# A change to a kernel

A Trainium2 kernel in Tile for eight cores. Each change is traced through the code before it is run; then its result is given, and at the end why.

## The inputs

From the reference program:

~~~python
kernel_name = 'mk_seq_postln_d1_jaxref_r8_f17f9a'
~~~

The reference program's inputs, by name, type and shape, before any split over the cores:

~~~text
L0_attn_x: bfloat16 [1, 1024, 512]
L0_attn_wq: bfloat16 [512, 4096]
L0_attn_wk: bfloat16 [512, 1024]
L0_attn_wv: bfloat16 [512, 1024]
L0_attn_wo: bfloat16 [4096, 512]
L0_ffn_ln_w: bfloat16 [512]
L0_ffn_gate_w: bfloat16 [1792, 512]
L0_ffn_up_w: bfloat16 [1792, 512]
L0_ffn_down_w: bfloat16 [512, 1792]
~~~

## The kernel

This version passes the check below.

~~~python
import numpy as np
import ml_dtypes
import concourse.bass as bass
from concourse import mybir
from concourse.libnrt import PhysicalAddress, get_dma_mask_from_physical
BF = mybir.dt.bfloat16
F32 = mybir.dt.float32
ALU = mybir.AluOpType
ACTF = mybir.ActivationFunctionType
ET = mybir.EngineType
T, HID, HD, NH = 1024, 512, 128, 4
GROUPS = [list(range(8))]
IT = 112
RMS_EPS = 1e-5
LN_EPS = 1e-5
SCALE = float(1.0 / np.sqrt(HD))
RL_LO, RL_HI = float(np.exp(-60.0)), float(np.exp(40.0))
T0 = (5, 0)
NT = (3, 5)
M = (48, 80)
def input_shard_spec():
    c = ("core_a", "core_b", "hbm")
    return {
        "L0_attn_wq": (None, c),
        "L0_attn_wk": (None, c),
        "L0_attn_wv": (None, c),
        "L0_ffn_ln_w": (c,),
        "L0_ffn_gate_w": (None, c),
        "L0_ffn_up_w": (None, c),
        "L0_ffn_down_w": (None, c),
    }
def _rank0(arm):
    k = int(arm) % 128
    for dst in range(k - k % 8, k - k % 8 + 8):
        pa = PhysicalAddress.from_phys(dst, node_id=arm.node_id_4)
        if pa.to_logical() == arm.logical - arm.logical % 8:
            return pa, get_dma_mask_from_physical(k, dst)
def _rope_tables():
    THETA, FACTOR, HI_FF, LO_FF, ORIG_MAX = (500000.0, 8.0, 4.0, 1.0, 1024)
    inv = 1.0 / THETA ** (np.arange(0, HD, 2, dtype=np.float64) / HD)
    wavelen = 2.0 * np.pi / inv
    low_wl = ORIG_MAX / LO_FF
    high_wl = ORIG_MAX / HI_FF
    smooth = (ORIG_MAX / wavelen - LO_FF) / (HI_FF - LO_FF)
    scaled = np.where(wavelen > low_wl, inv / FACTOR, inv)
    mid = (wavelen <= low_wl) & (wavelen >= high_wl)
    scaled = np.where(mid, (1 - smooth) * inv / FACTOR + smooth * inv, scaled)
    inv = scaled.astype(np.float32)
    pos = np.arange(T, dtype=np.float32)
    fr = pos[:, None] * inv[None, :]
    emb = np.concatenate([fr, fr], axis=-1)
    return np.cos(emb).T.copy(), np.sin(emb).T.copy()
def kernel(tc, ins, outs):
    nc = tc.nc
    out = outs[0]
    x = ins["L0_attn_x"]
    cos_np, sin_np = _rope_tables()
    sin_np[64:128] *= -1.0
    tab = nc.inline_tensor(
        np.concatenate([cos_np, sin_np], axis=1).astype(ml_dtypes.bfloat16), name="ropetab"
    )
    with (
        tc.sbuf_pool(name="w", bufs=1) as wp,
        tc.sbuf_pool(name="pt", bufs=4) as pp,
        tc.sbuf_pool(name="tmp", bufs=2) as tp,
        tc.psum_pool(name="ps_s", bufs=2) as ps_s,
        tc.psum_pool(name="ps_o", bufs=2) as ps_o,
        tc.psum_pool(name="ps_m", bufs=2) as ps_m,
    ):
        warm = wp.tile([128, 512], BF, name="warm")
        nc.vector.memset(warm[:], 0.0)
        warm2 = wp.tile([128, 1], BF, name="warm2")
        ident_t = wp.tile([128, 128], BF, name="ident")
        ident = ident_t[:]
        mask_t = wp.tile([128, 128], BF, name="mask")
        mask = mask_t[:]
        x_sb = wp.tile([128, 2880], BF, name="x_sb")
        xs = x_sb[:, 0:2048].rearrange("p (t h) -> p t h", t=4)
        xo = wp.tile([128, 256], BF, name="xo")
        xoT = wp.tile([128, 2, 128], BF, name="xoT")
        wq = wp.tile([128, 4, 512], BF, name="wq")
        wk = wp.tile([128, 4, 128], BF, name="wk")
        wv = wp.tile([128, 4, 128], BF, name="wv")
        wo = wp.tile([128, 32, 512], BF, name="wo")
        tabs = wp.tile([128, 2, T], BF, name="tabs")
        gw = wp.tile([128, 7, 128], BF, name="gw")
        uw = wp.tile([128, 7, 128], BF, name="uw", tag="gu")
        dw = wp.tile([128, 4, 2 * IT], BF, name="dw")
        lnw = wp.tile([128, 1], BF, name="lnw")
        xres = [wp.tile([80, HID], BF, name=f"xres{c}") for c in range(2)]
        z0 = wp.tile([80, HID], BF, name="z0")
        nx0 = wp.tile([128, HID], BF, name="nx0")
        aoT0 = wp.tile([128, 4, 80], BF, name="aoT0")
        nc.gpsimd.memset(ident, 1.0)
        nc.gpsimd.affine_select(
            ident, ident, pattern=[[1, 128]], compare_op=ALU.is_equal, fill=0.0, base=0, channel_multiplier=-1
        )
        nc.gpsimd.memset(mask, 1.0)
        nc.gpsimd.affine_select(
            mask, mask, pattern=[[1, 128]], compare_op=ALU.is_ge, fill=0.0, base=0, channel_multiplier=-1
        )
        slab = wp.tile([128, 2, 7, 128], BF, name="slab")
        wall = wp.tile([128, 8, 1792], BF, name="wall")
        dwall = wp.tile([128, 7, 1024], BF, name="dwall")
        send = [wp.tile([128, NT[c], NH, 128], BF, name=f"send{c}") for c in (0, 1)]
        recv_t = [wp.tile([(128, 80)[c], 8, HID], BF, name=f"recv{c}") for c in (0, 1)]
        recv = [recv_t[c][0 : M[c]] for c in (0, 1)]
        nc.vector.memset(recv_t[0][:], 0.0)
        res = [wp.tile([M[c], HID], BF, name=f"res{c}") for c in range(2)]
        gat_t = wp.tile([128, 7, HID], BF, name="gat")
        gat = [gat_t[80:128], gat_t[0:80]]
        cnt = wp.tile([1, 16], BF, name="cnt")
        cnts = wp.tile([1, 8, 16], BF, name="cnts")
        rls = wp.tile([128, NH, 8], F32, name="rls")
        bad = wp.tile([128, 32], F32, name="bad")
        badc = wp.tile([128, 1], BF, name="badc")
        ones = wp.tile([128, 80], BF, name="ones")
        flag_f = wp.tile([1, 1], F32, name="flag_f")
        flag = wp.tile([1, 1], mybir.dt.int32, name="flag")
        nc.gpsimd.memset(ones[:], 1.0)
        nc.gpsimd.memset(cnt[:], 0.0)
        eps = wp.tile([80, 1], F32, name="eps")
        nc.gpsimd.memset(eps[:], LN_EPS)
        mhalf = wp.tile([80, 1], F32, name="mhalf")
        nc.gpsimd.memset(mhalf[:], -0.5)
        lnwc = wp.tile([128, 1], F32, name="lnwc")
        v1 = wp.tile([128, 8, 129], BF, name="v1")
        nc.gpsimd.memset(v1[:, :, 128:129], 1.0)
        xTa = wp.tile([128, 4, 512], BF, name="xTa")
        xTb = wp.tile([128, 8, 256], BF, name="xTb")
        xTbv = xTb[:].rearrange("p (t a) (j c) -> p t a j c", a=2, j=2)
        kq = wp.tile([128, 1 + NH, T], BF, name="kq")
        aTv = lambda v: v.rearrange("p (k m) -> p k m", k=8)
        xaf, xbf = xTa[:].rearrange("p a b -> p (a b)"), xTb[:].rearrange("p a b -> p (a b)")
        aT = [
            [aTv(xbf[:, 384 * g : 384 * g + 384]) for g in range(4)],
            [aTv(xaf[:, 640 * g : 640 * g + 640]) for g in range(3)] + [aTv(x_sb[:, 2240:2880])],
        ]
        hTs = [x_sb[:, 1120 * c : 1120 * c + 1120].rearrange("p (n m) -> p n m", n=14) for c in (0, 1)]
        dwp = gw[:].rearrange("p a b -> p (a b)").rearrange("p (k n i) -> p k n i", k=4, n=14)
        shared = [xTb[:], wall[:], dwall[:], cnts[:], gat[0], gat[1]] + recv
        cx = {}
        with (
            tc.collective(replica_groups=GROUPS, shared_outs=shared, sems=8) as cc,
            tc.manual_schedule(engines={ET.PE, ET.SP, ET.Activation}),
        ):
            cx["cc"], cx["sems"] = cc, cc.sems
            xv = x[0].rearrange("(t p) h -> p t h", p=128)
            tabv = tab[:, :].rearrange("p (c t) -> p c t", c=2)
            def load_x(eng, t, n=1):
                eng.dma_start(out=xs[:, t : t + n, :], in_=xv[:, t : t + n, :])
            load_x(nc.sync, 0)
            load_x(nc.scalar, 1)
            load_x(nc.sync, 2)
            load_x(nc.scalar, 3)
            def load_w(eng, wt, key, n0, n1):
                eng.dma_start(
                    out=wt[:].rearrange("p (a j) n -> p a j n", a=2)[:, :, :, n0:n1],
                    in_=ins[key].rearrange("(a p j) n -> p a j n", a=2, j=2)[:, :, :, n0:n1],
                )
            load_w(nc.sync, wk, "L0_attn_wk", 0, 128)
            pid = nc.sync.partition_id()
            nc.sync.dma_start(
                out=xo[:],
                in_=x[0, 512:1024]
                .rearrange("(t p) (a c) -> t p a c", p=128, a=2)[bass.ds(pid // 2, 1), :, bass.ds(pid % 2, 1), :]
                .rearrange("t p a c -> p (t a c)"),
            )
            for a in range(2):
                nc.scalar.dma_start(
                    out=wq[:, 2 * a : 2 * a + 2].rearrange("p j n -> p (j n)"),
                    in_=ins["L0_attn_wq"].rearrange("(a p j) n -> a p (j n)", a=2, j=2)[a],
                )
            nc.sync.dma_start(out=tabs[:, :, 0:512], in_=tabv[:, :, 0:512])
            load_w(nc.sync, wv, "L0_attn_wv", 0, 128)
            nc.sync.dma_start(out=tabs[:, :, 512:1024], in_=tabv[:, :, 512:1024])
            def zeros():
                for t in (xres[0], z0, nx0, aoT0):
                    nc.gpsimd.memset(t[:], 0.0)
            def zero_gat():
                for arm in tc.SwitchCoreId([ET.Pool]):
                    if arm.logical % 8:
                        nc.gpsimd.memset(gat_t[:], 0.0)
            def load_gu():
                for b in range(2):
                    nc.sync.dma_start(
                        out=lnw[64 * b : 64 * b + 64, :], in_=ins["L0_ffn_ln_w"].rearrange("(p o) -> p o", o=1)
                    )
                nc.gpsimd.tensor_scalar_mul(lnwc[:], lnw[:], float((1.0 + RMS_EPS) ** -0.5))
                for wt, key in ((gw, "L0_ffn_gate_w"), (uw, "L0_ffn_up_w")):
                    nc.sync.dma_start(
                        out=wt[:].rearrange("p j c -> p (j c)"),
                        in_=ins[key].rearrange("(p n) h -> p (n h)", p=128),
                    )
            def load_dw():
                nc.sync.dma_start(out=dw[:], in_=ins["L0_ffn_down_w"].rearrange("(k p) n -> p k n", p=128))
            def load_rest():
                xr = x[0].rearrange("(m r) h -> m r h", r=8)
                for c in (1, 0):
                    nc.sync.dma_start(
                        out=xres[c][0 : M[c]],
                        in_=xr[16 * T0[c] : 16 * T0[c] + M[c], bass.ds(pid, 1), :].rearrange("m r h -> m (r h)"),
                    )
                wov = ins["L0_attn_wo"].rearrange("(k p) n -> p k n", p=128)
                for i in range(2):
                    nc.sync.dma_start(out=wo[:, 16 * i : 16 * i + 16], in_=wov[:, 16 * i : 16 * i + 16])
            nc.scalar.activation(warm2[:], warm[:, 0:1], ACTF.Exp)
            pw = ps_m.tile([128, 512], F32, name="psm")
            for _ in range(4):
                nc.tensor.matmul(pw[:], warm[:, 0:128], warm[:], start=True, stop=True)
            st = {}
            def xtr(t):
                pool, name = ((ps_s, "pss"), (ps_m, "psm"))[t // 2]
                pt = pool.tile([128, 4, 128], BF, name=name)
                for k in range(4):
                    c = 256 * (k // 2)
                    nc.tensor.transpose(pt[:, k, :], xs[:, t, c + k % 2 : c + 256 : 2], ident)
                nc.vector.tensor_copy(xTa[:, :, bass.ts(t, 128)], pt[:])
            def share_x():
                pt = ps_s.tile([128, 2, 128], BF, name="pss")
                for j in range(2):
                    nc.tensor.transpose(pt[:, j, :], xo[:, j:256:2], ident)
                nc.scalar.copy(xoT[:], pt[:])
                nc.scalar.copy(lnw[:], xoT[:, 0, 0:1])
                cc, sem = cx["cc"], cx["sems"][7]
                inc = cc.remote_dma_broadcast_einops(
                    xTb[:], xoT[:].rearrange("p j c -> p (j c)"), remote_sem=sem, repeat="R p f -> S p R f"
                )
                cc.wait_inc(sem, inc, acquire=[xTb[:]])
            def proj_rope(units, psum, pool_t1=False, defer=False, own=False):
                pool, name = psum
                raw, t1, t2 = (
                    tp.tile([128, 1, 512], BF, name=n + "o", bufs=1) if own else tp.tile([128, 2, 512], BF, name=n)
                    for n in ("raw", "t1", "t2")
                )
                for b, (ii, hf) in enumerate(units):
                    ps = pool.tile([128, 512], F32, name=name)
                    n = 256 if (ii, hf) == (0, 0) else 512
                    for o in range(0, 512, n):
                        for k in range(4):
                            w = wk[:, k, :] if ii == 0 else wq[:, k, 128 * ii - 128 : 128 * ii]
                            if hf:
                                nc.tensor.matmul(
                                    ps[:].rearrange("p (t c) -> p t c", t=4), w, xTbv[:, :, k // 2, k % 2, :],
                                    start=k == 0, stop=k == 3,
                                )
                            else:
                                nc.tensor.matmul(
                                    ps[:, o : o + n], w, xTa[:, k, o : o + n], start=k == 0, stop=k == 3
                                )
                    if (ii, hf) == (1, 0):
                        share_x()
                    cos, sin = (tabs[:, a, bass.ts(hf, 512)] for a in range(2))
                    nc.scalar.copy(raw[:, b], ps[:])
                    (nc.gpsimd if pool_t1 else nc.vector).tensor_mul(t1[:, b], raw[:, b], cos)
                    def rest(b=b, ii=ii, hf=hf, sin=sin):
                        nc.vector.tensor_mul(t2[0:64, b], raw[64:128, b], sin[64:128])
                        nc.vector.tensor_mul(t2[64:128, b], raw[0:64, b], sin[0:64])
                        nc.vector.tensor_add(kq[:, ii, bass.ts(hf, 512)], t1[:, b], t2[:, b])
                    if not (defer and b == len(units) - 1):
                        rest()
                return rest
            def vproj(g):
                pv = ps_m.tile([128, 4, 128], F32, name="psm")
                for t in range(4):
                    for k in range(4):
                        nc.tensor.matmul(
                            pv[:, t, :], xTbv[:, t, k // 2, k % 2, :] if g else xTa[:, k, bass.ts(t, 128)], wv[:, k, :], start=k == 0, stop=k == 3
                        )
                nc.scalar.copy(v1[:, 4 * g : 4 * g + 4, 0:128], pv[:])
            def slab_gu(wi, wt):
                pt = ps_m.tile([128, 7, 128], BF, name="psm")
                for j in range(7):
                    nc.tensor.transpose(pt[:, j, :], wt[:, j, :], ident)
                nc.vector.tensor_scalar(slab[:, wi], pt[:], lnwc[:], None, op0=ALU.mult)
            def permute_d():
                nc.vector.tensor_copy(dwp.rearrange("p k n i -> p k i n"), dw[:].rearrange("p k (i n) -> p k i n", n=14))
            def slab_d():
                dslab = wp.tile([IT, 1024], BF, name="dslab", tag="gu")
                pt = ps_m.tile([IT, 2, 512], BF, name="psm")
                for a in range(2):
                    for k in range(4):
                        nc.tensor.transpose(
                            pt[:, a, bass.ts(k, 128)],
                            dwp[:, k, 7 * a : 7 * a + 7, :].rearrange("p n i -> p (n i)"), ident,
                        )
                nc.vector.tensor_copy(dslab[:], pt[:].rearrange("p a b -> p (a b)"))
                return dslab
            def gather(dst, src, sem):
                cc = cx["cc"]
                inc = cc.remote_dma_broadcast_einops(
                    dst, src.rearrange_multi_partition("(n i) c -> n i c", i=16), remote_sem=sem,
                    repeat="R n i c -> S (R i) n c",
                )
                cc.wait_inc(sem, inc, acquire=[dst])
            PLAN = {
                1: (
                    ([(0, 0, 0, 0, 4), (1, 0, 1, 1, 3)], (0, 4, 2)),
                    (
                        [(0, 0, 2, 2, 2), (0, 2, 3, 3, 1), (0, 3, 0, 4, 1)]
                        + [(1, 0, 4, 4, 1), (1, 1, 1, 4, 1), (1, 2, 2, 4, 1), (1, 3, 3, 4, 1)],
                        (0, 2, 3),
                    ),
                ),
                0: (
                    ([(0, 0, 0, 5, 3), (1, 0, 1, 5, 3)], None),
                    ([(0, 0, 2, 5, 3), (1, 0, 3, 5, 3)], None),
                    ([(0, 0, 4, 5, 3), (1, 0, 5, 5, 3)], (3, 1, 1)),
                    ([(0, 0, 6, 6, 2), (0, 2, 7, 7, 1)], (0, 2, 2)),
                ),
            }
            def s_group(c, h, g):
                if g == 0:
                    st[c, h] = dict(P=pp.tile([128, 2816], BF, name="P"), at={}, tot=0)
                d = st[c, h]
                blocks, diag = PLAN[c][g]
                ps = ps_s.tile([128, 2, 512], F32, name="pss")
                n0 = sum(b[4] for b in blocks if b[0] == 0)
                n1 = sum(b[4] for b in blocks if b[0] == 1)
                for bank, o, j, t, n in blocks:
                    nc.tensor.matmul(
                        ps[:, bank, 128 * o : 128 * (o + n)], kq[:, 0, bass.ts(j, 128)],
                        kq[:, 1 + h, 128 * t : 128 * (t + n)], start=True, stop=True,
                    )
                    for i in range(n):
                        d["at"][j, t + i] = d["tot"] + 128 * (n0 * bank + o + i)
                dst = d["P"][:, d["tot"] : d["tot"] + 128 * (n0 + n1)]
                if n0 == n1:
                    dst, src = dst.rearrange("p (b q) -> p b q", b=2), ps[:, :, 0 : 128 * n0]
                else:
                    src = ps[:].rearrange("p a b -> p (a b)")[:, 0 : 128 * (n0 + n1)]
                nc.scalar.activation(dst, src, ACTF.Exp, scale=SCALE)
                if diag:
                    o, step, n = diag
                    o = d["tot"] + 128 * o
                    blk = d["P"][:, o : o + 128 * step * n].rearrange("p (b q) -> p b q", b=n)[:, :, 0:128]
                    nc.vector.tensor_mul(blk, blk, mask.unsqueeze(1).to_broadcast([128, n, 128]))
                d["tot"] += 128 * (n0 + n1)
            def av(c, h, ts, psum=(ps_o, "pso")):
                d = st[c, h]
                n, t0 = len(ts), ts[0]
                po = psum[0].tile([128, 3, 129], F32, name=psum[1])
                for i, ti in enumerate(ts):
                    t = T0[c] + ti
                    for j in range(t + 1):
                        o = d["at"][j, t]
                        nc.tensor.matmul(po[:, i, :], d["P"][:, o : o + 128], v1[:, j, :], start=j == 0, stop=j == t)
                rl = rls[:, h, T0[c] + t0 : T0[c] + t0 + n]
                nc.vector.reciprocal(rl, po[:, 0:n, 128])
                nc.vector.tensor_mul(
                    send[c][:, t0 : t0 + n, h, :], po[:, 0:n, 0:128], rl.unsqueeze(2).to_broadcast([128, n, 128])
                )
            def exchange(c):
                cc, sem = cx["cc"], cx["sems"][1 + c]
                inc = cc.remote_dma_broadcast_einops(
                    recv[c], send[c][:].rearrange("p t h d -> p t (h d)"), remote_sem=sem,
                    rearrange="R (a S) t c -> S (t a) R c",
                )
                cc.wait_inc(sem, inc, acquire=[recv[c]])
            def ln_stats(halves, m):
                s6 = tp.tile([80, 2, 6], F32, name="s6")
                for i in range(2):
                    nc.vector.bn_stats(s6[0:m, i], halves[i])
                mv = tp.tile([80, 2], F32, name="mv")
                nc.vector.bn_aggr(mv[0:m], s6[0:m])
                return mv
            def ln_scale(mv, m, rms, pool_nb=False):
                rs = tp.tile([80, 1], F32, name=f"rs{rms}")
                eps = LN_EPS * RMS_EPS / (1.0 + RMS_EPS) if rms else LN_EPS
                vv = tp.tile([80, 1], F32, name=f"vv{rms}")
                nc.vector.tensor_scalar_add(vv[0:m], mv[0:m, 1:2], eps)
                nc.gpsimd.tensor_tensor(rs[0:m], vv[0:m], mhalf[0:m], op=ALU.pow)
                nb = tp.tile([80, 1], F32, name=f"nb{rms}")
                if pool_nb:
                    nc.gpsimd.tensor_scalar(nb[0:m], rs[0:m], mv[0:m, 0:1], -1.0, op0=ALU.mult, op1=ALU.mult)
                else:
                    nc.vector.scalar_tensor_tensor(
                        nb[0:m], rs[0:m], -1.0, mv[0:m, 0:1], op0=ALU.mult, op1=ALU.mult
                    )
                return rs, nb
            def ln_apply(dst, halves, mv, rs, nb, m, both, perm=False):
                for i in (1, 0):
                    d, src = dst[:, bass.ts(i, 256)], halves[i]
                    if perm:
                        d = dst.rearrange("m (k x) -> m k x", k=4)[:, :, 64 * i : 64 * i + 64]
                        d = d.rearrange("m k (r i) -> m k r i", r=4)
                        src = src.rearrange("m (r k i) -> m k r i", k=4, r=4)
                    if i == 0 and both:
                        nc.vector.tensor_scalar(d, src, mv[0:m, 0:1], rs[0:m], op0=ALU.subtract, op1=ALU.mult)
                    else:
                        nc.scalar.activation(d, src, ACTF.Identity, scale=rs[0:m], bias=nb[0:m])
            fs = [{}, {}]
            def tr(c, g, psum=(ps_m, "psm"), copy=nc.vector.tensor_copy):
                m = M[c]
                pt = psum[0].tile([128, 8, m], BF, name=psum[1])
                for i in range(8):
                    k = 8 * g + i
                    nc.tensor.transpose(
                        pt[:, i, :], recv_t[c][:, k // 4, bass.ts(k % 4, 128)], ident[0 : (128, 80)[c], 0:m]
                    )
                copy(aT[c][g], pt[:])
            def oproj(c, g, part=False, ks=range(8)):
                m = M[c]
                if g == 0 and "py" not in fs[c]:
                    fs[c]["py"] = ps_m.tile([128, 4, 128], F32, name="psm")
                    for hc in range(4):
                        nc.tensor.matmul(
                            fs[c]["py"][:, hc, 0:m], xres[c][:, bass.ts(hc, 128)], ident[0:80, 0:m], start=hc == 0,
                            stop=False, skip_group_check=True,
                        )
                    if part:
                        return
                py = fs[c]["py"]
                for k in [8 * g + k for k in ks]:
                    for hc in range(4):
                        nc.tensor.matmul(
                            py[:, hc, 0:m], wo[:, k, bass.ts(hc, 128)], aT[c][g][:, k % 8, :], start=False,
                            stop=k == 31 and hc == 3, skip_group_check=True,
                        )
                if g == 3:
                    yT = aoT0 if c == 0 else tp.tile([128, 4, 80], BF, name="aoT", bufs=1)
                    for b in (0, 2) if c == 1 else (0,):
                        e = b + 2 if c == 1 else 4
                        nc.vector.tensor_copy(yT[:, b:e, 0:m], py[:, b:e, 0:m])
                    fs[c]["aoT"] = yT
            def transpose_rows(halves, yT, m):
                for i in range(len(halves)):
                    for b in range(2):
                        nc.tensor.matmul(
                            halves[i][:, bass.ts(b, 128)], yT[:, 2 * i + b, 0:m], ident, start=b == 0, stop=b == 1,
                            skip_group_check=True,
                        )
            def resid(c):
                m = M[c]
                tiles = [ps_o.tile([128, 256], F32, name="pso")[:] for i in range(2)]
                transpose_rows([t[0:80] for t in tiles], fs[c]["aoT"], 80)
                halves = [t[0:m] for t in tiles]
                mv = ln_stats(halves, m)
                fs[c].update(halves=halves, mv=mv)
                scale(c, "rms")
            def scale(c, what):
                fs[c][what] = ln_scale(fs[c]["mv"], M[c], int(what == "rms"), True)
            def apply(c, what):
                m, f = M[c], fs[c]
                t = {"z": z0, "nx": nx0}[what] if c == 0 else tp.tile([80, HID], BF, name=what, bufs=1)
                rs, nb = f["rms" if what == "nx" else "ln"]
                ln_apply(t[0:m], f["halves"], f["mv"], rs, nb, m, what == "nx", what == "nx")
                f[what] = t
            def nxtr(c):
                m = M[c]
                K = (128, 80)[c]
                pt = ps_m.tile([128, 4, 128], BF, name="psm")
                for k in range(4):
                    nc.tensor.transpose(pt[:, k, 0:m], fs[c]["nx"][0:K, bass.ts(k, 128)], ident[0:K, 0:m])
                nxT = tp.tile([128, 4, 80], BF, name="nxT")
                nc.vector.tensor_copy(nxT[:, :, 0:m], pt[:, :, 0:m])
                fs[c]["nxT"] = nxT
                fs[c]["hT"] = hTs[c]
            def gateup(c, q):
                m = M[c]
                n = min(4, 14 - 4 * q)
                nxT, hT = fs[c]["nxT"], fs[c]["hT"]
                if c == 1:
                    pg_t = ps_s.tile([128, 2, 512], F32, name="pss")
                else:
                    pool, name = ((ps_s, "pss"), (ps_o, "pso"))[q // 2]
                    pg_t = pool.tile([128, 2, 192], F32, name=name)
                for i in range(n):
                    for w in range(2):
                        for k in range(4):
                            b, o = (4 * q + i) % 2, 896 * w + 128 * ((4 * q + i) // 2)
                            nc.tensor.matmul(
                                pg_t[:, w, i * m : i * m + m], wall[:, 4 * b + k, o : o + 128], nxT[:, k, 0:m],
                                start=k == 0, stop=k == 3,
                            )
                g, u = pg_t[:, 0, 0 : n * m], pg_t[:, 1, 0 : n * m]
                th = tp.tile([128, 320], F32, name="th", bufs=4)
                nc.scalar.activation(th[:, 0 : n * m], g, ACTF.Silu)
                nc.vector.tensor_mul(
                    hT[:, 4 * q : 4 * q + n, 0:m],
                    th[:, 0 : n * m].rearrange("p (a b) -> p a b", a=n),
                    u.rearrange("p (a b) -> p a b", a=n),
                )
            def down(c, f, ns=range(14), hcs=None):
                m = M[c]
                cols = range(4) if f is None else (2 * f, 2 * f + 1)
                hcs = hcs or cols
                if ns[0] == 0:
                    pool, name = ((ps_s, "pss"), (ps_m, "psm"))[c]
                    pd_t = pool.tile([128, 4, 128], F32, name=name)
                    fs[c]["pd", f] = pd = {hc: pd_t[:, i, 0:m] for i, hc in enumerate(cols)}
                    if f == 1:
                        pd[3] = ps_o.tile([128, 128], F32, name="pso")[:, 0:m]
                    fs[c]["pd_t", f] = pd_t
                    for hc in cols:
                        nc.tensor.matmul(
                            pd[hc], fs[c]["z"][0:80, bass.ts(hc, 128)], ident[0:80, 0:m],
                            start=f == 1 or hc == cols[0], stop=False, skip_group_check=True,
                        )
                pd = fs[c]["pd", f]
                for n in ns:
                    for hc in hcs:
                        o = 512 * (n // 7) + 128 * hc
                        nc.tensor.matmul(
                            pd[hc], dwall[:, n % 7, o : o + 128], fs[c]["hT"][:, n, 0:m],
                            start=False, stop=n == 13 and (f == 1 or hc == cols[-1]), skip_group_check=True,
                        )
                if ns[-1] == 13:
                    if ("yT", f) not in fs[c] or hcs[0] == cols[0]:
                        fs[c]["yT", f] = tp.tile(
                            [128, len(cols), 80 if f is None else m], BF, name="yT" if f is None else f"yT{f}", bufs=1
                        )
                    yT = fs[c]["yT", f]
                    if f == 1:
                        nc.vector.tensor_copy(yT[:, hcs[0] - 2, 0:m], pd[hcs[0]])
                    else:
                        nc.vector.tensor_copy(yT[:, :, 0:m], fs[c]["pd_t", f][:, 0 : len(cols), 0:m])
            def back(c):
                m = M[c]
                halves = fs[c]["out"] = []
                for i in range(2):
                    pf_t = ps_m.tile([128, 256], F32, name="psm")
                    halves.append(pf_t[0:m, :])
                transpose_rows(halves, fs[c]["yT", None], m)
                fs[c]["mv"] = ln_stats(halves, m)
            def back_half(c, f):
                m = M[c]
                if f == 0:
                    fs[c].update(out=[], s6=tp.tile([80, 2, 6], F32, name="s6"))
                pool, name = ((ps_o, "pso"), (ps_m, "psm"))[f]
                pf_t = pool.tile([128, 256], F32, name=name)
                pf = pf_t[0:m, :]
                fs[c]["out"].append(pf)
                transpose_rows([pf], fs[c]["yT", f], m)
                s6 = fs[c]["s6"]
                nc.vector.bn_stats(s6[0:m, f], pf)
                if f == 1:
                    mv = tp.tile([80, 2], F32, name="mv")
                    nc.vector.bn_aggr(mv[0:m], s6[0:m])
                    fs[c]["mv"] = mv
            def finish(c, scale=None):
                m, mv, halves = M[c], fs[c]["mv"], fs[c]["out"]
                if c == 1:
                    rs, nb = scale or ln_scale(mv, m, 0)
                else:
                    rs = tp.tile([80, 1], F32, name="rs0")
                    nc.scalar.activation(rs[0:m], mv[0:m, 1:2], ACTF.Sqrt, bias=eps[0:m])
                    nc.vector.reciprocal(rs[0:m], rs[0:m])
                    nb = tp.tile([80, 1], F32, name="nb0")
                    nc.vector.scalar_tensor_tensor(
                        nb[0:m], rs[0:m], -1.0, mv[0:m, 0:1], op0=ALU.mult, op1=ALU.mult
                    )
                ln_apply(res[c][:, 0:HID], halves, mv, rs, nb, m, True)
                cc, sem = cx["cc"], cx["sems"][3 + c]
                for arm in tc.SwitchCoreId([ET.Pool]):
                    pa, mask = _rank0(arm)
                    r = arm.logical % 8
                    if r:
                        cc.remote_dma(
                            gat[c][:, r - 1, :], res[c][:], remote_sem=sem, pid=pa.pnc, routing_id=pa.rid,
                            dma_engine_mask=mask,
                        )
                    else:
                        chip = int(arm) % 128 - int(arm) % 8
                        me = int(arm) % 128
                        inc = sum(
                            get_dma_mask_from_physical(k, me).bit_count() for k in range(chip, chip + 8) if k != me
                        )
                        cc.wait_inc(sem, inc, acquire=[gat[c]])
            def store(c):
                ov = out[0].rearrange("(m r) h -> m r h", r=8)
                ov = ov[16 * T0[c] : 16 * T0[c] + M[c]]
                nc.sync.dma_start(out=ov[:, 0, :], in_=res[c][:])
                nc.sync.dma_start(out=ov[:, 1:8, :], in_=gat[c])
            def count_bad():
                r = rls[:].rearrange("p a b -> p (a b)")
                nc.vector.tensor_scalar(bad[:], r, RL_LO, None, op0=ALU.is_ge)
                nc.vector.scalar_tensor_tensor(bad[:], r, RL_HI, bad[:], op0=ALU.is_le, op1=ALU.mult)
                nc.vector.tensor_scalar(bad[:], bad[:], -1.0, 1.0, op0=ALU.mult, op1=ALU.add)
                with nc.allow_low_precision("a count: only whether it is zero matters"):
                    nc.vector.tensor_reduce(badc[:], bad[:], op=ALU.add, axis=mybir.AxisListType.X)
            def share_bad():
                pb = ps_o.tile([80, 1], F32, name="pso")
                nc.tensor.matmul(pb[:], ones[:], badc[:], start=True, stop=True)
                nc.vector.tensor_copy(cnt[:, 0:1], pb[0:1])
                cc, sem = cx["cc"], cx["sems"][6]
                inc = cc.remote_dma_broadcast_einops(cnts[:], cnt[:], remote_sem=sem, repeat="R p c -> S p R c")
                cc.wait_inc(sem, inc, acquire=[cnts[:]])
            def any_bad():
                nc.vector.tensor_reduce(
                    flag_f[:], cnts[:, :, 0:1], op=ALU.add, axis=mybir.AxisListType.XY
                )
                nc.vector.tensor_scalar(flag_f[:], flag_f[:], 0.5, None, op0=ALU.is_ge)
                nc.vector.tensor_copy(flag[:], flag_f[:])
            def safe_attention(c, h):
                for ti in range(NT[c]):
                    t = T0[c] + ti
                    w = 128 * (t + 1)
                    ps = ps_s.tile([128, 2, 512], F32, name="pss")
                    for b in range((w + 511) // 512):
                        n = min(512, w - 512 * b)
                        nc.tensor.matmul(
                            ps[:, b, 0:n], kq[:, 1 + h, bass.ts(t, 128)], kq[:, 0, 512 * b : 512 * b + n],
                            start=True, stop=True,
                        )
                    sc = wq[:].rearrange("p a b -> p (a b)").bitcast(F32)
                    nc.scalar.copy(sc[:, 0:w], ps[:].rearrange("p a b -> p (a b)")[:, 0:w])
                    nc.gpsimd.affine_select(
                        sc[:, 128 * t : w], sc[:, 128 * t : w], pattern=[[-1, 128]], compare_op=ALU.is_ge,
                        fill=-3e38, base=0, channel_multiplier=1,
                    )
                    mx = tp.tile([128, 1], F32, name="mx")
                    nc.vector.tensor_reduce(mx[:], sc[:, 0:w], op=ALU.max, axis=mybir.AxisListType.X)
                    nc.vector.tensor_scalar_mul(mx[:], mx[:], -SCALE)
                    P = pp.tile([128, 2816], BF, name="P")
                    l = tp.tile([128, 1], F32, name="l")
                    nc.scalar.activation(
                        P[:, 0:w], sc[:, 0:w], ACTF.Exp, scale=SCALE, bias=mx[:], accum_out=l[:]
                    )
                    nc.vector.reciprocal(l[:], l[:])
                    nc.vector.tensor_scalar_mul(P[:, 0:w], P[:, 0:w], l[:])
                    pt = ps_m.tile([128, T], BF, name="psm")
                    for j in range(t + 1):
                        nc.tensor.transpose(pt[:, bass.ts(j, 128)], P[:, bass.ts(j, 128)], ident)
                    nc.vector.tensor_copy(P[:, 1024 : 1024 + w], pt[:, 0:w])
                    po = ps_o.tile([128, 128], F32, name="pso")
                    for j in range(t + 1):
                        nc.tensor.matmul(
                            po[:], P[:, 1024 + 128 * j : 1152 + 128 * j], v1[:, j, 0:128], start=j == 0, stop=j == t
                        )
                    nc.scalar.copy(send[c][:, ti, h, :], po[:])
            for t in range(4):
                xtr(t)
            O, Mm, S = (ps_o, "pso"), (ps_m, "psm"), (ps_s, "pss")
            proj_rope(((0, 0), (1, 0)), O)
            proj_rope(((2, 0), (3, 0)), Mm)
            zeros()
            load_gu()
            load_dw()
            vproj(0)
            rope4 = proj_rope(((4, 0),), O, True, True, True)
            s_group(1, 0, 0)
            load_rest()
            proj_rope(((0, 1), (1, 1)), O, True)
            s_group(1, 1, 0)
            proj_rope(((2, 1), (3, 1)), Mm, True)
            s_group(1, 2, 0)
            rope4()
            rope4 = proj_rope(((4, 1),), O, True, True, True)
            s_group(1, 0, 1)
            av(1, 0, (0, 1))
            vproj(1)
            s_group(1, 3, 0)
            av(1, 1, (0, 1))
            rope4()
            s_group(1, 1, 1)
            av(1, 2, (0, 1), Mm)
            av(1, 0, (2, 3, 4))
            s_group(1, 2, 1)
            av(1, 3, (0, 1), Mm)
            av(1, 1, (2, 3, 4))
            s_group(1, 3, 1)
            s_group(0, 0, 0)
            av(1, 2, (2, 3, 4))
            s_group(0, 0, 1)
            av(1, 3, (2, 3, 4))
            exchange(1)
            s_group(0, 0, 2)
            slab_gu(0, gw)
            permute_d()
            s_group(0, 0, 3)
            slab_gu(1, uw)
            gather(wall[:], slab[:].rearrange("p w j c -> p (w j c)"), cx["sems"][0])
            zero_gat()
            fill = {
                (1, 0): [(tr, 0)], (1, 1): [(tr, 1)], (1, 2): [(oproj, 0)], (1, 3): [(tr, 2)],
                (2, 1): [(tr, 3)],
            }
            for h in range(NH - 1):
                for g in range(4):
                    s_group(0, h + 1, g)
                    if g == 1:
                        av(0, h, (0, 1))
                    if g == 3:
                        av(0, h, (2,))
                    for f, a in fill.get((h, g), ()):
                        f(1, a)
                    if (h, g) == (0, 3):
                        dslab = slab_d()
            nc.scalar.activation(warm2[:], st[0, 3]["P"][:, 2687:2688], ACTF.Silu)
            oproj(1, 1, ks=range(3))
            av(0, 3, (0, 1))
            av(0, 3, (2,))
            exchange(0)
            with tc.manual_schedule(engines={ET.DVE, ET.Pool}):
                count_bad()
                oproj(1, 1, ks=range(3, 8))
                oproj(1, 2)
                share_bad()
                gather(dwall[:], dslab[:], cx["sems"][5])
                oproj(1, 3)
                tr(0, 0, S, nc.scalar.copy)
                tr(0, 1, S, nc.scalar.copy)
                oproj(0, 0, True)
                resid(1)
                oproj(0, 0)
                tr(0, 2, S)
                tr(0, 3, S)
                apply(1, "nx")
                scale(1, "ln")
                apply(1, "z")
                oproj(0, 1)
                oproj(0, 2)
                nxtr(1)
                oproj(0, 3)
                gateup(1, 0)
                resid(0)
                scale(0, "ln")
                gateup(1, 1)
                apply(0, "nx")
                gateup(1, 2)
                gateup(1, 3)
                apply(0, "z")
                down(1, None, range(7))
                nxtr(0)
                down(1, None, range(7, 14))
                gateup(0, 0)
                back(1)
                gateup(0, 1)
                fin = ln_scale(fs[1]["mv"], M[1], 0, True)
                gateup(0, 2)
                gateup(0, 3)
                finish(1, fin)
                nc.scalar.activation(warm2[:], warm[:, 0:1], ACTF.Sqrt)
                down(0, 0, range(8))
                down(0, 1, range(4))
                down(0, 0, range(8, 14))
                down(0, 1, range(4, 14), (2,))
                down(0, 1, range(4, 14), (3,))
                back_half(0, 0)
                back_half(0, 1)
                finish(0)
            any_bad()
            store(1)
            store(0)
        redo = nc.values_load(flag[:], min_val=0, max_val=1)
        with tc.If(redo != 0):
            with tc.collective(replica_groups=GROUPS, shared_outs=shared[4:], sems=4) as cc:
                cx["cc"], cx["sems"] = cc, [None] + list(cc.sems)
                for c in (1, 0):
                    for h in range(NH):
                        safe_attention(c, h)
                    exchange(c)
                for c in (1, 0):
                    fs[c].pop("py")
                    for g in range(4):
                        tr(c, g, S)
                        oproj(c, g)
                    resid(c)
                    scale(c, "ln")
                    apply(c, "nx")
                    apply(c, "z")
                    nxtr(c)
                    for q in range(4):
                        gateup(c, q)
                    down(c, None)
                    back(c)
                    finish(c)
                    store(c)
~~~

## The check

Each version is built for the chip and then run in the instruction-level simulator with its race detector on. The run must end, and the outputs must be finite and agree with the reference within bounds. A version can fail by a data race, a semaphore race, a deadlock, NaN or inf, wrong values, a read of memory that it has not written, or a refusal by the build. The simulator fills memory that was never written with NaN and refuses most reads of bytes that still belong to an earlier tile. Tile gives a tile its slot at its first write; tiles of one tag take their slots in the order in which the code first writes them, while other ready work may be reordered; a deadlock over slots is found when the kernel is built.

## Change 1, to the kernel above

~~~diff
--- before.py
+++ after.py
@@ -14,6 +14,7 @@
 RMS_EPS = 1e-5
 LN_EPS = 1e-5
 SCALE = float(1.0 / np.sqrt(HD))
+GROUP_ROWS = (((1, 4), (4, 8)), ((1, 8),))
 RL_LO, RL_HI = float(np.exp(-60.0)), float(np.exp(40.0))
 T0 = (5, 0)
 NT = (3, 5)
@@ -141,7 +142,7 @@
         shared = [xTb[:], wall[:], dwall[:], cnts[:], gat[0], gat[1]] + recv
         cx = {}
         with (
-            tc.collective(replica_groups=GROUPS, shared_outs=shared, sems=8) as cc,
+            tc.collective(replica_groups=GROUPS, shared_outs=shared, sems=9) as cc,
             tc.manual_schedule(engines={ET.PE, ET.SP, ET.Activation}),
         ):
             cx["cc"], cx["sems"] = cc, cc.sems
@@ -551,27 +552,31 @@
                         nb[0:m], rs[0:m], -1.0, mv[0:m, 0:1], op0=ALU.mult, op1=ALU.mult
                     )
                 ln_apply(res[c][:, 0:HID], halves, mv, rs, nb, m, True)
-                cc, sem = cx["cc"], cx["sems"][3 + c]
+                cc = cx["cc"]
+                sems = (cx["sems"][3 + c], cx["sems"][8] if c == 0 else cx["sems"][3 + c])
                 for arm in tc.SwitchCoreId([ET.Pool]):
                     pa, mask = _rank0(arm)
                     r = arm.logical % 8
                     if r:
                         cc.remote_dma(
-                            gat[c][:, r - 1, :], res[c][:], remote_sem=sem, pid=pa.pnc, routing_id=pa.rid,
+                            gat[c][:, r - 1, :], res[c][:], remote_sem=sems[r // 4], pid=pa.pnc, routing_id=pa.rid,
                             dma_engine_mask=mask,
                         )
                     else:
                         chip = int(arm) % 128 - int(arm) % 8
                         me = int(arm) % 128
-                        inc = sum(
-                            get_dma_mask_from_physical(k, me).bit_count() for k in range(chip, chip + 8) if k != me
-                        )
-                        cc.wait_inc(sem, inc, acquire=[gat[c]])
+                        for lo, hi in GROUP_ROWS[c]:
+                            inc = sum(
+                                get_dma_mask_from_physical(k, me).bit_count() for k in range(chip + lo, chip + hi)
+                            )
+                            cc.wait_inc(sems[lo // 4], inc, acquire=[gat[c][:, lo - 1 : hi - 1, :]])
             def store(c):
                 ov = out[0].rearrange("(m r) h -> m r h", r=8)
                 ov = ov[16 * T0[c] : 16 * T0[c] + M[c]]
                 nc.sync.dma_start(out=ov[:, 0, :], in_=res[c][:])
-                nc.sync.dma_start(out=ov[:, 1:8, :], in_=gat[c])
+                for lo, hi in GROUP_ROWS[c]:
+                    eng = nc.sync if lo < 4 else nc.scalar
+                    eng.dma_start(out=ov[:, lo:hi, :], in_=gat[c][:, lo - 1 : hi - 1, :])
             def count_bad():
                 r = rls[:].rearrange("p a b -> p (a b)")
                 nc.vector.tensor_scalar(bad[:], r, RL_LO, None, op0=ALU.is_ge)
@@ -745,8 +750,8 @@
             store(0)
         redo = nc.values_load(flag[:], min_val=0, max_val=1)
         with tc.If(redo != 0):
-            with tc.collective(replica_groups=GROUPS, shared_outs=shared[4:], sems=4) as cc:
-                cx["cc"], cx["sems"] = cc, [None] + list(cc.sems)
+            with tc.collective(replica_groups=GROUPS, shared_outs=shared[4:], sems=5) as cc:
+                cx["cc"], cx["sems"] = cc, [None, *cc.sems[:4], None, None, None, cc.sems[4]]
                 for c in (1, 0):
                     for h in range(NH):
                         safe_attention(c, h)
~~~

### Trace

1. The hunks, in order.
   - `GROUP_ROWS` is added: for c=0 the pairs (1,4) and (4,8), for c=1 the pair (1,8).
   - The first collective goes from `sems=8` to `sems=9`.
   - `finish` forms `sems`, a pair: indices 3 and 8 for c=0, index 4 twice for c=1. Senders use `sems[r // 4]`. Rank 0 waits once per group and acquires a slice of `gat[c]`. The filter `if k != me` goes away, and the range is `chip + lo` to `chip + hi`.
   - `store` splits the `gat` DMA by group; the group with lo=4 goes to `nc.scalar`.
   - The redo collective takes `sems=5`, and its list is rebuilt to length 9.
   - No tile, pool tag, PSUM bank or matmul changes.

2. Are the semaphore indices in range and unshared in the first collective? Index 0 serves `gather(wall...)`, 1 and 2 serve `exchange`, 3 and 4 serve `finish`, 5 serves `gather(dwall...)`, 6 serves `share_bad`, 7 serves `share_x`. Index 8 is the ninth of nine and nothing else names it. The Trainium skill gives 256 hardware semaphores per NeuronCore, so one more is small in itself. That is in range.

3. The redo list: `[None, *cc.sems[:4], None, None, None, cc.sems[4]]` has 1+4+3+1 = 9 entries. Index 1 is sems[0], 2 is sems[1], 3 is sems[2], 4 is sems[3], 8 is sems[4]. The If body calls `exchange(c)` (1, 2) and `finish(c)` (3, 4, 8). `share_x`, `gather` and `share_bad` are not called there, so no `None` is used. `finish` evaluates `cx["sems"][8]` only for c=0, and it exists.

4. Do sender and waiter name the same semaphore for the same rows?
   - c=0: r=1,2,3 give `r // 4` = 0, index 3, rows r-1 = 0,1,2. r=4..7 give 1, index 8, rows 3..6. Waiter lo=1: `lo // 4` = 0, index 3, slice 0:3. Waiter lo=4: index 8, slice 3:7.
   - c=1: both members are index 4; the single wait at lo=1 takes slice 0:7.
   
   Rows and semaphores agree, and no increment of one group can meet the other group's wait for c=0.

5. Do the counts agree? The old sum ran over all eight physical k except `me`. The new one runs over physical `chip + lo .. chip + hi - 1`, while the senders choose the group by logical `r`. For c=1 the range is chip+1..chip+7, which equals the old set exactly when `me == chip`. For c=0, k = chip+1..3 stands for logical 1..3 and chip+4..7 for logical 4..7 under a mapping that keeps order.
   `_rank0` searches `dst` for `pa.to_logical()`, so the code allows for a mapping that is not the identity. On a chip where logical 0 sits at another physical core, one range would include `me` and leave out chip+0. Even then the sum changes only if the mask's `bit_count()` differs by source, or between self and another core. The bodies of `PhysicalAddress` and `get_dma_mask_from_physical` are not printed. With the identity on the simulated eight cores, each wait equals its senders' total: three masks on index 3 and four on index 8. This remains a risk that the printed lines cannot settle.

6. Could calling the mask with source equal to destination raise an error in some arm at build? `_rank0` already calls `get_dma_mask_from_physical(k, dst)` in rank 0's own arm, where dst is k. The call is thus made with equal arguments before the new loop; it returns.

7. Slices: `gat[0]` is `gat_t[80:128]`, 48 partitions by 7 by 512. `gat[c][:, 0:3, :]` and `gat[c][:, 3:7, :]` are inside it, 3+4 = 7. `ov` for c=0 is 48 rows by 8 by 512: `ov[:, 0]`, `ov[:, 1:4]`, `ov[:, 4:8]` cover 8 rows without overlap. For c=1, `ov[:, 1:8]` with `gat[1][:, 0:7]` is the earlier access. Source and destination shapes match: 48x3x512 and 48x4x512.

8. Is each DMA read ordered after the data lands? In the rank-0 arm, Pool waits index 3 and acquires 0:3, then waits index 8 and acquires 3:7. The sync DMA reads 0:3, the scalar DMA 3:7. Each slice is a view of the shared tile, and the read overlaps the acquire that covers it, so Tile's dependency tracking puts the semaphore between them. On other ranks `zero_gat` memsets the whole `gat_t` on Pool, and the same tracking orders the reads after it. No byte is read unwritten: rank 0 gets all seven rows, others get zeros.

9. Is a DMA from `nc.scalar` legal and free of a cycle? The Trainium skill's DMA page lists Sync and Scalar as HWDGE issuers; this is a plain bf16 copy with no cast or transpose. In the manual order on Activation the new DMA comes after `finish(0)`'s Sqrt and Identity activations, which write `res[0]` before the sends. Remote sends depend on those activations and on nothing after the DMA. The scalar DMA is the last Activation work in the collective, so no other core waits behind it there.

10. Do the two waits in one Pool arm block one another? Senders 4..7 do not wait for rank 0's first wait; their Pool simply issues the send. Waiting index 3 first and index 8 second only delays. Reuse of `gat` in the redo: `shared[4:]` still lists `gat[0]` and `gat[1]`, so the new scalar read is of a buffer declared to the second collective, and both `store` writes to `out` in the redo overlap the earlier ones in tracked DRAM ranges.

11. Weighing. Indices, list positions, row slices, DRAM ranges and the issuing queue close. The riskiest new access is the read of `gat[0][:, 3:7, :]` by the scalar DMA, closed by `cc.wait_inc(sems[lo // 4], inc, acquire=[gat[c][:, lo - 1 : hi - 1, :]])`. What stays open is physical ranges standing for logical ranks in `inc`; a wrong count there would show as a hang or as a wait met too early. Nothing printed shows the counts to differ on the simulated cores, so the forecast is a pass with that reservation.

Verdict before the run: it passes the check (chance of passing: 71 in 100).

### Result

The version failed with a semaphore race.

~~~text
concourse.bass_interp.WorkerRaceCondition: Worker process crashed during simulation: 1 (exit code 1)
Worker 1 raised bass_rust.SemaphoreRace: Pool (I-9673) waits for semaphore $104 collective_3_88 >= 24, which can be met part-way through core 3 (I-2594) (incremented it to 16), core 1 (I-2592) (incremented it to 32): on hardware the wait may pass before all of it has landed.
~~~

## Trying a fix

Step 5 found this: `inc` sums masks over physical cores, while senders pick `sems[r // 4]` by logical `r`. The wait on $104 expects 24; cores 3 and 1 raise it to 16 and 32, past that count. Likely the mapping is permuted, so `inc` must select sources by logical rank.

~~~diff
--- before.py
+++ after.py
@@ -568,5 +568,7 @@
                         for lo, hi in GROUP_ROWS[c]:
                             inc = sum(
-                                get_dma_mask_from_physical(k, me).bit_count() for k in range(chip + lo, chip + hi)
+                                get_dma_mask_from_physical(k, me).bit_count()
+                                for k in range(chip, chip + 8)
+                                if lo <= PhysicalAddress.from_phys(k, node_id=arm.node_id_4).to_logical() % 8 < hi
                             )
                             cc.wait_inc(sems[lo // 4], inc, acquire=[gat[c][:, lo - 1 : hi - 1, :]])
~~~

For each group the sum now runs over exactly the physical sources whose logical rank lies in `lo` to `hi - 1`, with the masks those senders use. Rank 0 falls out by itself, also for c=1 and in the redo. `from_phys` and `to_logical` are called as in `_rank0`. What remains is a fault in the split reads or the scalar DMA that the race hid, which steps 7 to 9 make unlikely. Chance of passing: 88 in 100.

The patched version passed the check.

The run bears out the selection by logical rank. Were the two numberings the same, the new filter would pick the old ranges, so they differ on the simulated cores. The patch cures the fault: it changes what is waited for, gives up nothing of the split and adds no order between groups. The one sum serves both values of `c` and the redo. No single group was tested alone, and the patched version was not run on a chip.

## Why change 1 failed

The deciding rule is that a declared count must equal what the senders on that semaphore add; it comes from the code and the message. Before the change, the sum over all `k != me` took in every other core on one semaphore, so it did not depend on how logical ranks map to physical cores. The Trainium skill's DMA page adds that an intermediate value does not tell which bytes have landed.

On a chip with this mapping the harm is real (not run).

The trace in hindsight. Step 5 came to the place and let it go: "With the identity on the simulated eight cores, each wait equals its senders' total". The identity was assumed. `_rank0` searches for the `dst` whose `to_logical()` is rank 0, which is needed only if the two numberings may differ. Step 5 named the risk, then step 11 set it aside.

Step 8 rested on the same count when it took `acquire` to mean that the data had landed, and step 11 did so when it called the read of `gat[0][:, 3:7, :]` closed.

Steps 8 and 10 have Pool waiting in turn; by default `cc.wait_inc` executes nothing. This core's later accesses to the acquired buffer wait for the count, and so does the end of the kernel.

Step 9 is also wrong that the Sqrt and Identity activations write `res[0]`: the Sqrt writes `rs`, the Identity writes only the i = 1 half, and with `both` true `ln_apply` writes the i = 0 half with `nc.vector.tensor_scalar`.

To carry over. When one wait over all peers is split into waits per group, check that the counted cores are chosen by the same numbering, logical or physical, that picks the sender's semaphore.
